# A change to a kernel

A Trainium2 kernel in raw Bass. Each change is traced through the code before it is run; then its result is given, and at the end why.

## The inputs

From the reference program:

~~~python
kernel_name = 'mk_xattn_seq_d4_seqx_r8_0dcd55'
~~~

The reference program's inputs, by name, type and shape:

~~~text
x: float32 [4, 256, 160]
ctx_2048: float32 [4, 256, 256]
fside_S_0: float32 [256]
L0_xattn_W_q: float32 [160, 160]
L0_xattn_W_k: float32 [256, 160]
L0_xattn_W_v: float32 [256, 160]
L0_xattn_W_k_ip: float32 [256, 160]
L0_xattn_W_v_ip: float32 [256, 160]
L0_xattn_W_out: float32 [160, 160]
L0_xattn_b_out: float32 [160]
L1_xattn_Wq: float32 [160, 160]
L1_xattn_Wk: float32 [256, 160]
L1_xattn_Wv: float32 [256, 160]
L1_xattn_Wk_ip: float32 [256, 160]
L1_xattn_Wv_ip: float32 [256, 160]
L1_xattn_Wout: float32 [160, 160]
L1_xattn_bout: float32 [160]
L2_xattn_Wq: float32 [160, 160]
L2_xattn_Wk: float32 [160, 256]
L2_xattn_Wv: float32 [160, 256]
L2_xattn_Wk_ip: float32 [160, 256]
L2_xattn_Wv_ip: float32 [160, 256]
L2_xattn_Wo: float32 [160, 160]
L2_xattn_bo: float32 [160]
L3_xattn_to_q_w: float32 [160, 160]
L3_xattn_to_k_w: float32 [256, 160]
L3_xattn_to_v_w: float32 [256, 160]
L3_xattn_to_k_object_w: float32 [256, 160]
L3_xattn_to_v_object_w: float32 [256, 160]
L3_xattn_to_k_others_w: float32 [256, 160]
L3_xattn_to_v_others_w: float32 [256, 160]
L3_xattn_to_k_ip_w: float32 [256, 160]
L3_xattn_to_v_ip_w: float32 [256, 160]
L3_xattn_to_out_w: float32 [160, 160]
L3_xattn_to_out_b: float32 [160]
~~~

## The kernel

This version passes the check below. Parts that the changes do not touch are left out, as marked.

~~~python
from contextlib import ExitStack
import concourse.bass as bass
from concourse import mybir
F32 = mybir.dt.float32
BF16 = mybir.dt.bfloat16
ACT = mybir.ActivationFunctionType
ALU = mybir.AluOpType
AX = mybir.AxisListType
P = 128
B, S, C, E, T = 4, 256, 160, 256, 256
H, D = 20, 8
NL = 4
SLOTS = NL * B
SCALE = float(D) ** -0.5
HALF = C // 2
QUADS = H // 4
NS = H // 2
NPROD = 6
ROWS = NPROD * D
QT = S // P
KT = T // P
EPS2 = 1e-24
SEGS = [
    [(0, 252), (252, 256)],
    [(0, 77), (77, 256)],
    [(0, 77), (77, 256)],
    [(0, 77), (77, 81), (81, 85), (85, 256)],
]
NTEXT = 77
PATTERN = [0, 1, 1, 2]
HROWS = [32, 32, 32, 64]
NIP0 = 4
def layer(s):
    return s // B
def batch(s):
    return s % B
def v_parts(l):
    segs = SEGS[l][:1] if l == 0 else SEGS[l]
    pairs = [(c, g) for c in range(KT) for g, (a, z) in enumerate(segs) if a < (c + 1) * P and z > c * P]
    return [pairs[i:i + 3] for i in range(0, len(pairs), 3)]
def t_rounds(l):
    units = H * HROWS[l] // P
    n = 3 if l < 3 else 4
    return [list(range(i, min(i + n, units))) for i in range(0, units, n)]
def score_quad(s, j):
    g = s * QUADS + j - 2
    return g // QUADS + 2, g % QUADS
AT_AT = {s: 8 if s < B else 12 if s == B else 6 for s in range(1, SLOTS + 1)}
def hops(s):
    at = [[] for _ in range(H)]
    ahead, next2, following, now, last = [x if 0 <= x < SLOTS else None for x in (s + 3, s + 2, s + 1, s, s - 1)]
    if last is not None:
        late = [("T", last, n, qt) for n in range(1, len(t_rounds(layer(last)))) for qt in range(QT)]
        for i, key in enumerate(late):
            at[i].append(key)
        at[AT_AT[s]].append(("AT", last))
        at[AT_AT[s] + 2].append(("OUT", last))
    if next2 is not None and layer(next2) == 1:
        at[2].append(("PT", next2))
        at[4].append(("SEM", next2))
        at[5].append(("SEMT", next2))
    if ahead is not None:
        at[3].append(("K", ahead))
        at[15 if s == B else 13].append(("Q", ahead))
        if layer(ahead) == 1:
            at[18].append(("FULL", ahead))
    if s == -1:
        at[9].append(("NORM", 0))
    if following is not None:
        for n in range(len(v_parts(layer(following)))):
            at[6 + 8 * n].append(("V", following, n))
        at[11].append(("M", following))
        if layer(following) == 0:
            at[10].append(("VIP", following, 0))
            at[12].append(("VIP", following, 1))
    if now is not None:
        at[16].append(("T", now, 0, 0))
        at[17].append(("T", now, 0, 1))
    return at
SPLIT_MAXIMA = 8
IP_NORMS, IP_ROOT, IP_LOGITS, IP_EXP, IP_WEIGHTS = 1, 3, 3, 5, 5
FIRST, LAST = -3, SLOTS
def hop_banks(s):
    return [5] if 0 <= s < B else [5, 6]
def score_banks(s):
    return [2, 3] if s < 2 * B else [2, 3, 7]
def exp_banks(s):
    return [0, 1, 7] if layer(s) == 1 else [0, 1]
class Plan:
    def __init__(self):
        self.hop, n, used = {}, 0, {5: 0, 6: 0}
        for s in range(FIRST, LAST + 1):
            for pos in hops(s):
                for key in pos:
                    bank = hop_banks(s)[n % len(hop_banks(s))]
                    self.hop[key] = (n, bank, used[bank])
                    used[bank] += 1
                    n += 1
        on6 = [(n, k, used) for k, (n, bank, used) in self.hop.items() if bank == 6]
        start = self.hop[("K", 3)][0]
        self.hops_on_6_before_text = sum(1 for n, _, _ in on6 if n < start)
        self.first_on_6_after_text = min((n, k) for n, k, _ in on6 if n > start)[1]
        self.unit, last, n = {}, {}, 0
        for a in range(SLOTS):
            for j in range(QUADS):
                for u in range(4):
                    banks = score_banks(a - 2 + (j + 2) // QUADS)
                    bank = banks[n % len(banks)]
                    self.unit[(a, j, u)] = (n, bank, last.get(bank))
                    last[bank] = n
                    n += 1
        self.st, last = {}, {}
        for n in range(SLOTS * H):
            banks = exp_banks(n // H)
            bank = banks[n % len(banks)]
            self.st[n] = (bank, last.get(bank))
            last[bank] = n
        self.st_on_7 = last[7]
        self.split, n = {}, 0
        for s in range(FIRST, LAST + 1):
            for pos in hops(s):
                for key in pos:
                    if key[0] in ("K", "Q"):
                        self.split[key] = n
                        n += 1
def program(nc, t):
    plan = Plan()
    with ExitStack() as ctx:
        def sb(name, shape, dt=F32):
            return ctx.enter_context(nc.sbuf_tensor(name, shape, dt))
        def sem(name):
            return ctx.enter_context(nc.semaphore(name))
        bank = [ctx.enter_context(nc.psum_tensor(f"bank{i}", [P, 512], F32)) for i in range(8)]
# ... lines 134 to 138 left out
        bo = sb("bo", [HALF, NL, 2])
        wk = [sb(f"wk{l}", [P, len(SEGS[l]), 2, C]) for l in range(NL)]
        wv = [sb(f"wv{l}", [P, len(SEGS[l]), 2, C]) for l in range(NL)]
        spatial = sb("spatial", [P, QT])
        segmask = sb("segmask", [P, 3, KT, 4])
# ... lines 144 to 155 left out
        probs = sb("probs", [P, 8, KT, S])
# ... lines 157 to 182 left out
        k_dram = nc.dram_tensor("k_dram", [SLOTS, 3, 2, HALF * T], BF16).ap()
        q_dram = nc.dram_tensor("q_dram", [SLOTS, 3, 2, HALF * S], BF16).ap()
        m_dram = nc.dram_tensor("m_dram", [SLOTS, 240, S], BF16).ap()
# ... lines 186 to 200 left out
        probs_ready = sem("probs_ready")
# ... lines 202 to 205 left out
        y_full = sem("y_full")
# ... lines 207 to 231 left out
        def heads_of(unit):
            return unit // 2, unit % 2
        def full_of(key):
            return plan.hop[key][0] + 1
        def hop_view(key):
            return bank[plan.hop[key][1]]
        def tr_view(l, key, units):
            r = HROWS[l]
            return hop_view(key)[:, 0:len(units) * P].rearrange("p (h r) -> p h r", r=r)
        def taken(eng, key):
            _, b, before = plan.hop[key]
            eng.wait_ge(hop_taken[b], before + 1)
        def last_values_hop(s):
            return ("V", s, len(v_parts(layer(s))) - 1)
        def st_count(s, h):
            return s * H + h + 1
        def quad_heads(j):
            return range(4 * j, 4 * j + 4)
        def k_dmas(s):
            return 8 if s < B or PATTERN[layer(s)] != PATTERN[layer(s) - 1] else 6
        def k_loaded_count(s):
            return 16 * sum(k_dmas(x) for x in range(batch(s), s + 1, B))
        @block.sync
        def _(sp):
            def load(dst, name, done):
                sp.dma_start(dst, t[name]).then_inc(done, 16)
            load(wk[0][:], "wk0", loaded_wk[0])
            sp.dma_start(ctxT[:, :, 0:T], t["ctxT"][:, :, 0:T]).then_inc(loaded_ctx[0], 16)
            load(wq[:], "wq", loaded_x)
            load(xT[:], "xT", loaded_x)
            def load_later(s):
# ... lines 263 to 272 left out
                if 0 <= s < NL - 1:
                    load(wk[s + 1][:], f"wk{s + 1}", loaded_wk[s + 1])
                    load(wv[s + 1][:], f"wv{s + 1}", loaded_w[s + 1])
            def stack(dst, src, order, done):
                for half in range(2):
                    for row, n, part, step in order:
                        a = src[part:part + (n if step else 1), half, :].rearrange("r (d x) -> r d x", d=D)
                        if not step and n > 1:
                            a = a.broadcast_to([n, D, NS * T])
                        sp.dma_start(dst[64 * half + row * D:64 * half + (row + n) * D, :], a).then_inc(done, 16)
            for s in range(FIRST, LAST):
                load_later(s)
                k = s + 3
                if k < SLOTS:
                    if k >= B:
                        sp.wait_ge(st_full, st_count(k - B, H - 1))
                    sp.wait_ge(split_ready, plan.split[("K", k)] + 1)
                    sp.dma_start(k_dram[k].rearrange("a h (p t) -> p (a h) t", p=HALF),
                                 ksplit[:].rearrange("p a h t -> p (a h) t")).then_inc(k_stored, 16)
# ... lines 292 to 317 left out
                if k < SLOTS:
                    sp.wait_ge(split_ready, plan.split[("Q", k)] + 1)
                    sp.dma_start(q_dram[k].rearrange("a h (p t) -> p (a h) t", p=HALF),
                                 qsplit[:].rearrange("p a h t -> p (a h) t")).then_inc(q_stored, 16)
# ... lines 322 to 329 left out
        def _(pe):
            mm = nc.tensor.matmul
            def begin(key):
                n, b, before = plan.hop[key]
                if before:
                    pe.wait_ge(hop_taken[b], before)
                if key == plan.first_on_6_after_text:
                    pe.wait_ge(y_free, B * H)
                return bank[b]
            def scores_for_max(a, j, u):
                qt, half = heads_of(u)
                n, b, last = plan.unit[(a, j, u)]
                if j == 0 and u == 0:
                    pe.wait_ge(k_loaded[batch(a)], k_loaded_count(a))
                    pe.wait_ge(q_loaded[batch(a)], 96 * (layer(a) + 1))
                if last is not None:
                    pe.wait_ge(s_free, last + 1)
                elif b == 7:
                    pe.wait_ge(probs_ready, plan.st_on_7 + 1)
                r0 = 64 * half
                out = bank[b]
                for i in range(2):
                    ins = mm(out[:, i * T:(i + 1) * T],
                             qstack[r0:r0 + ROWS, batch(a), 2 * j + i, qt * P:(qt + 1) * P],
                             kstack[r0:r0 + ROWS, batch(a), 2 * j + i, :],
                             start=True, stop=True)
                ins.then_inc(s_full, 1)
            def scores_for_exp(s, h):
                if h == 0:
                    pe.wait_ge(m_loaded[batch(s)], 32 * (layer(s) + 1))
                n = s * H + h
                b, last = plan.st[n]
                if last is not None:
                    pe.wait_ge(probs_ready, last + 1)
                elif b == 7:
                    pe.wait_ge(y_free, B * H)
                r0, rows = 64 * (h % 2), ROWS + 3 * len(SEGS[layer(s)])
                out = bank[b]
                for c in range(KT):
                    ins = mm(out[:, c * S:(c + 1) * S],
                             kstack[r0:r0 + rows, batch(s), h // 2, c * P:(c + 1) * P],
                             qstack[r0:r0 + rows, batch(s), h // 2, :],
                             start=True, stop=True)
                ins.then_inc(st_full, 1)
            def values_product(s, j):
                l = layer(s)
                rows, buf = HROWS[l], vals[PATTERN[l]]
                if j == 0:
                    pe.wait_ge(vals_marked, 2 if l == 3 else 1)
                    taken(pe, last_values_hop(s))
                pe.wait_ge(probs_ready, st_count(s, 4 * j + 3))
                n = s * QUADS + j
                if n:
                    pe.wait_ge(outT_ready, n)
                per = P // rows
                for g in range(4 // per):
                    for c in range(KT):
                        for i in range(per):
                            h = 4 * j + g * per + i
                            ins = mm(bank[4][i * rows:(i + 1) * rows, g * S:(g + 1) * S],
                                     buf[:, s % 2, c, h, :], probs[:, h % 8, c, :],
                                     start=(c == 0), stop=(c == 1))
                ins.then_inc(o_full, 1)
            def text_product(s, h):
                n = s * H + h
                if n >= 2:
                    pe.wait_ge(y_free, n - 1)
                elif n == 0:
                    pe.wait_ge(text_masked, 1)
                    pe.wait_ge(hop_taken[6], plan.hops_on_6_before_text)
                pe.wait_ge(probs_ready, st_count(s, h))
                out = bank[6 + n % 2]
                for qt in range(QT):
                    for c in range(KT):
                        ins = mm(out[:, qt * E:(qt + 1) * E], probs[:, h % 8, c, qt * P:(qt + 1) * P],
                                 text[:, KT * batch(s) + c, :], start=(c == 0), stop=(c == KT - 1))
                ins.then_inc(y_full, 1)
            def project(out, w, src, cols):
                for half in range(2):
                    for k in range(2):
                        ins = mm(out[0:HALF, half * cols:(half + 1) * cols], w[:, k, half * HALF:(half + 1) * HALF],
                                 src[:, k, :], start=(k == 0), stop=(k == 1))
                return ins
            def hop(key):
                kind, s = key[0], key[1]
                l, b = layer(s), batch(s)
                if kind == "NORM":
                    pe.wait_ge(ones_ready, 1)
                    pe.wait_ge(ipsq_ready, 1)
                    out = begin(key)
                    for e in range(2):
                        ins = mm(out[:, 0:B * NIP0], ones[:], ipsq[:, e].rearrange("p b n -> p (b n)"),
                                 start=(e == 0), stop=(e == 1))
                elif kind == "K":
                    if l == 0:
                        pe.wait_ge(loaded_ctx[b], 16)
                    if b == 0:
                        pe.wait_ge(loaded_wk[l], 16)
                    out = begin(key)
                    for half in range(2):
                        for g, (a, z) in enumerate(SEGS[l]):
                            for e in range(2):
                                ins = mm(out[0:HALF, half * T + a:half * T + z],
                                         wk[l][:, g, e, half * HALF:(half + 1) * HALF],
                                         ctxT[:, e, b * T + a:b * T + z], start=(e == 0), stop=(e == 1))
                elif kind == "Q":
                    if s == 0:
                        pe.wait_ge(loaded_x, 16 * 2)
                    if s >= B:
                        taken(pe, ("OUT", s - B))
                    out = begin(key)
                    ins = project(out, wq[:, l], xT[:, :, b * S:(b + 1) * S], S)
                elif kind == "M":
                    pe.wait_ge(maxsplit_ready, s + 1)
                    out = begin(key)[:].bitcast(BF16)
                    n = 3 * len(SEGS[l]) * H
                    for qt in range(QT):
                        flat = maxsplit[:, qt].rearrange("p a n -> p (a n)")
# ... lines 448 to 450 left out
                elif kind == "T":
# ... lines 452 to 456 left out
                    for i, u in enumerate(units):
                        ins = nc.tensor.transpose(out[:, i * P:(i + 1) * P], outT[:, u, qt * P:(qt + 1) * P],
                                                  ident[:])
                elif kind == "AT":
                    pe.wait_ge(attn_ready, s + 1)
                    out = begin(key)
# ... lines 463 to 470 left out
                elif kind == "V":
# ... lines 472 to 476 left out
                    for i, (c, g) in enumerate(v_parts(l)[key[2]]):
                        for e in range(2):
                            ins = mm(out[:, i * C:(i + 1) * C], ctxT[:, e, b * T + c * P:b * T + (c + 1) * P],
                                     wv[l][:, g, e, :], start=(e == 0), stop=(e == 1))
                    if l == 0:
                        for c in range(KT):
                            for e in range(2):
                                ins = mm(out[:, 2 * C + c * NIP0:2 * C + (c + 1) * NIP0],
                                         ctxT[:, e, b * T + c * P:b * T + (c + 1) * P],
                                         ctxT[:, e, (b + 1) * T - NIP0:(b + 1) * T], start=(e == 0), stop=(e == 1))
                elif kind == "VIP":
                    out = begin(key)
                    for i in range(3 if key[2] == 0 else 1):
                        col = (b + 1) * T - NIP0 + 3 * key[2] + i
                        for e in range(2):
                            ins = mm(out[:, i * C:(i + 1) * C], ctxT[:, e, col:col + 1].broadcast_to([P, P]),
                                     wv[0][:, 1, e, :], start=(e == 0), stop=(e == 1))
                elif kind == "FULL":
                    out = begin(key)
                    for e in range(2):
                        mm(out[0:NTEXT, 0:T - NTEXT], ctxT[:, e, b * T:b * T + NTEXT],
                           ctxT[:, e, b * T + NTEXT:(b + 1) * T], start=(e == 0), stop=(e == 1))
                    pe.wait_ge(full_ready, 2 * (b + 1))
                    for qt in range(QT):
                        for k in range(2):
                            ins = mm(out[:, 256 + qt * NTEXT:256 + (qt + 1) * NTEXT], qfull[:, k, qt * P:(qt + 1) * P],
                                     kfull[:, k, :], start=(k == 0), stop=(k == 1))
                elif kind == "PT":
                    pe.wait_ge(pfull_ready, b + 1)
                    out = begin(key)
                    for qt in range(QT):
                        ins = nc.tensor.transpose(out[0:NTEXT, qt * P:(qt + 1) * P], pfull[:, 1, qt, :], ident[:])
                elif kind == "SEM":
                    taken(pe, ("PT", s))
                    out = begin(key)
                    for qt in range(QT):
                        ins = mm(out[:, qt * T:(qt + 1) * T], pfullT[:, qt * P:(qt + 1) * P], textip[:],
                                 start=True, stop=True)
                elif kind == "SEMT":
                    out = begin(key)
                    for c in range(KT):
                        ins = mm(out[:, c * S:(c + 1) * S], textip[:, c * P:(c + 1) * P], pfullT[:],
                                 start=True, stop=True)
                ins.then_inc(hop_full, 1)
            for s in range(FIRST, LAST + 1):
                exp = 0 <= s < SLOTS
                for h, keys in enumerate(hops(s)):
                    j, u = divmod(h, 4)
                    a, k = score_quad(s, j)
                    if exp:
                        scores_for_exp(s, h)
                    if 0 <= a < SLOTS:
                        scores_for_max(a, k, u)
                    if exp and j:
                        if u == 1:
                            values_product(s, j - 1)
                        if layer(s) == 0:
                            text_product(s, h - 4)
                    for key in keys:
                        hop(key)
                if exp:
                    values_product(s, QUADS - 1)
                    if layer(s) == 0:
                        for h in quad_heads(QUADS - 1):
                            text_product(s, h)
        @block.scalar
        def _(act):
            def copy(out, in_, scale=None):
                if scale is None:
                    return nc.scalar.activation(out, in_, ACT.Copy)
                return nc.scalar.activation(out, in_, ACT.Copy, scale=scale)
            def exponentials(s, h):
                n = s * H + h
                if layer(s) == 1:
                    act.wait_ge(st_steered, n - B * H + 1)
                else:
                    act.wait_ge(st_full, n + 1)
                if n >= 8 and h % 4 == 0:
                    q = s * QUADS + h // 4
                    act.wait_ge(o_full, q - 1)
                    if q - 1 <= B * QUADS:
                        act.wait_ge(y_full, 4 * (q - 1))
                    elif q - 2 < B * QUADS:
                        act.wait_ge(y_full, B * H)
                nc.scalar.activation(probs[:, h % 8].rearrange("p c q -> p (c q)"), bank[plan.st[n][0]][:], ACT.Exp,
                                     scale=SCALE).then_inc(probs_ready, 1)
            def take_out(s, j):
                l = layer(s)
                n = s * QUADS + j
                per = 4 * HROWS[l] // P
                if j == 0 and s >= 1:
                    last = t_rounds(layer(s - 1))
                    act.wait_ge(hop_full, full_of(("T", s - 1, len(last) - 1, QT - 1)))
                act.wait_ge(o_full, n + 1)
                copy(outT[:, per * j:per * (j + 1), :],
                     bank[4][:, 0:per * S].rearrange("p (u q) -> p u q", u=per)).then_inc(outT_ready, 1)
            def square_norm(s, h):
                n = s * H + h
                if h == 0 and s >= 2:
                    act.wait_ge(attn_ready, s - 1)
                act.wait_ge(y_full, n + 1)
                for qt in range(QT):
                    y = bank[6 + n % 2][:, qt * E:(qt + 1) * E]
                    ins = nc.scalar.activation(y, y, ACT.Square, accum_out=norm2[:, s % 2, qt, h:h + 1])
                ins.then_inc(y_free, 1)
            def image_roots(s):
                act.wait_ge(norm_ready, s + 1)
                nc.scalar.activation(nrm[:, 3], nrm[:, 2], ACT.Sqrt).then_inc(root_ready, 1)
            def image_exponentials(s):
                act.wait_ge(fused_ready, s + 1)
                nc.scalar.activation(fused[:, 2], fused[:, 1], ACT.Exp, scale=SCALE).then_inc(fexp_ready, 1)
            def hop(key):
                kind, s = key[0], key[1]
                l, b = layer(s), batch(s)
                n, hb, _ = plan.hop[key]
                src = bank[hb]
                if kind == "NORM":
                    taken(act, key)
                    nc.scalar.activation(ipn[:, 1], ipn[:, 0], ACT.Sqrt).then_inc(root_ready, 1)
                elif kind in ("K", "Q"):
                    act.wait_ge(hop_full, n + 1)
                    dst, stored = (ksplit, k_stored) if kind == "K" else (qsplit, q_stored)
                    if s:
                        act.wait_ge(stored, 16 * s)
                    if l == 1:
                        if kind == "K":
                            if b:
                                act.wait_ge(hop_full, full_of(("FULL", s - 1)))
                            copy(kfull[:], src[0:HALF].rearrange("p (h t) -> p h t", h=2)[:, :, 0:NTEXT])\
                                .then_inc(full_ready, 1)
                        else:
                            copy(qfull[:].rearrange("p h q -> p (h q)"), src[0:HALF]).then_inc(full_ready, 1)
                    copy(dst[:, 0].rearrange("p h t -> p (h t)"), src[0:HALF]).then_inc(high_ready, 1)
                elif kind == "M":
                    act.wait_ge(hop_full, n + 1)
                    if s:
                        act.wait_ge(m_stored, 16 * s)
                    nblk = 3 * len(SEGS[l]) * H // 120
                    copy(maxT[:, 0:nblk].rearrange("p n q -> p (n q)"), src[:].bitcast(BF16)[0:120, 0:nblk * S])\
                        .then_inc(hop_taken[hb], 1)
                elif kind == "AT":
                    act.wait_ge(hop_full, n + 1)
                    copy(attnT[:].rearrange("p h q -> p (h q)"), src[0:HALF]).then_inc(hop_taken[hb], 1)
                elif kind == "V":
                    act.wait_ge(hop_full, n + 1)
                    buf = vals[PATTERN[l]]
                    if key[2] == 0:
                        act.wait_ge(vals_zeroed, 3 if l == 3 else 2)
                        if s >= 2:
                            act.wait_ge(o_full, (s - 1) * QUADS)
                    for i, (c, g) in enumerate(v_parts(l)[key[2]]):
                        ins = copy(buf[:, s % 2, c, :, 9 * g:9 * g + D],
                                   src[:, i * C:(i + 1) * C].rearrange("p (h d) -> p h d", h=H),
                                   segmask[:, PATTERN[l], c, g:g + 1])
                    if l == 0:
                        for c in range(KT):
                            ins = copy(buf[:, s % 2, c, :, 9:9 + NIP0],
                                       src[:, 2 * C + c * NIP0:2 * C + (c + 1) * NIP0].unsqueeze(1)
                                       .broadcast_to([P, H, NIP0]), segmask[:, 0, c, 0:1])
                    ins.then_inc(hop_taken[hb], 1)
                elif kind == "VIP":
                    act.wait_ge(hop_full, n + 1)
                    if s >= 2 and key[2] == 0:
                        act.wait_ge(attn_ready, s - 1)
                    m = 3 if key[2] == 0 else 1
                    copy(v_ip[:, s % 2, 3 * key[2]:3 * key[2] + m, :],
                         src[:, 0:m * C].rearrange("p (n c) -> p n c", n=m)).then_inc(hop_taken[hb], 1)
                elif kind == "FULL":
                    act.wait_ge(hop_full, n + 1)
                    if b:
                        act.wait_ge(hop_full, full_of(("SEMT", s - 1)))
                    copy(textip[:, NTEXT:T], src[0:NTEXT, 0:T - NTEXT]).then_inc(textip_ready, 1)
                    act.wait_ge(bias_ready, b + 1)
                    for qt in range(QT):
                        ins = nc.scalar.activation(pfull[:, 0, qt, :], src[:, 256 + qt * NTEXT:256 + (qt + 1) * NTEXT],
                                                   ACT.Exp, bias=fstat[:, 1, qt:qt + 1], scale=SCALE,
                                                   accum_out=fstat[:, 2, qt:qt + 1])
                    ins.then_inc(hop_taken[hb], 1)
                elif kind == "PT":
                    act.wait_ge(hop_full, n + 1)
                    copy(pfullT[:], src[0:NTEXT, 0:S]).then_inc(hop_taken[hb], 1)
                elif kind == "SEM":
                    act.wait_ge(hop_full, n + 1)
                    if b >= 2:
                        act.wait_ge(s_free, (s - 1) * 4 * QUADS)
                    copy(semq[:, s % 2], src[:], 0.5).then_inc(hop_taken[hb], 1)
                elif kind == "SEMT":
                    act.wait_ge(hop_full, n + 1)
                    if b == 3:
                        act.wait_ge(st_steered, st_count(s - 3 - B, H - 1))
                    copy(semk[:, s % 3], src[:], 0.5).then_inc(hop_taken[hb], 1)
            for s in range(FIRST, LAST + 1):
                exp = 0 <= s < SLOTS
                if s == -1:
                    act.wait_ge(loaded_const, 16 * 6)
                for h, keys in enumerate(hops(s)):
                    j, u = divmod(h, 4)
                    if exp:
                        exponentials(s, h)
                        if j:
                            if u == 1:
                                take_out(s, j - 1)
                            if layer(s) == 0:
                                square_norm(s, h - 4)
                    if h == IP_ROOT and s >= 1 and layer(s - 1) == 0:
                        image_roots(s - 1)
                    if h == IP_EXP and s >= 1 and layer(s - 1) == 0:
                        image_exponentials(s - 1)
                    for key in keys:
                        hop(key)
                if exp:
                    take_out(s, QUADS - 1)
                    if layer(s) == 0:
                        for h in quad_heads(QUADS - 1):
                            square_norm(s, h)
        @block.vector
        def _(dve):
            steps = [0]
            def link(ins):
                steps[0] += 1
                ins.then_inc(dve_step, 1)
                dve.wait_ge(dve_step, steps[0])
            tt, ts, stt = nc.vector.tensor_tensor, nc.vector.tensor_scalar, nc.vector.scalar_tensor_tensor
            def maxima(a, j, u):
                qt, half = heads_of(u)
                n, b, _ = plan.unit[(a, j, u)]
                l = layer(a)
                if j == 0 and u == 0 and a >= 2:
                    dve.wait_ge(maxsplit_ready, a - 1)
                dve.wait_ge(s_full, n + 1)
                src = bank[b][:].rearrange("p (s t) -> p s t", s=2)
                dst = negmax[:, a % 2, qt, 0:len(SEGS[l]) * H]\
                    .rearrange("p (g e s) -> p s g e", g=len(SEGS[l]), e=2)[:, 2 * j:2 * j + 2, :, half]
                if l == 1 and j == 0 and u == 0:
                    taken(dve, ("SEM", a))
                def take(g, z):
                    lo, hi = SEGS[l][g][0], SEGS[l][z - 1][1]
                    return nc.vector.tensor_reduce(
                        dst[:, :, g:z], src[:, :, lo:hi].rearrange("p s (g k) -> p s g k", g=z - g),
                        AX.X, ALU.max, negate=True)
# ... lines 717 to 731 left out
            def steer(s, h):
                n = s * H + h
                if h == 0:
                    taken(dve, ("SEMT", s))
                dve.wait_ge(st_full, n + 1)
                scores = bank[plan.st[n][0]][:]
                tt(scores, scores, semk[:, s % 3], ALU.add).then_inc(st_steered, 1)
            def wide(x):
                return x.unsqueeze(3).broadcast_to([P, QT, H, NIP0])
            def image_norms(s):
                dve.wait_ge(y_free, (s + 1) * H)
                link(tt(nrm[:, 0], norm2[:, s % 2], rsum[:, :, :, 0], ALU.mult))
                link(tt(nrm[:, 1], nrm[:, 0], rsum[:, :, :, 0], ALU.mult))
                nc.vector.tensor_scalar_max(nrm[:, 2], nrm[:, 1], EPS2).then_inc(norm_ready, 1)
            def image_logits(s):
                flat = fused[:].rearrange("p i q h n -> p i (q h) n")
                line = fused[:].rearrange("p i q h n -> p i (q h n)")
                dve.wait_ge(root_ready, s + 2)
                link(nc.vector.reciprocal(nrm[:, 0], nrm[:, 3]))
                link(tt(fused[:, 0], dots[:], wide(nrm[:, 0]), ALU.mult))
                link(tt(flat[:, 1], flat[:, 0], ipn[:, 2, batch(s)].unsqueeze(1).broadcast_to([P, QT * H, NIP0]),
                        ALU.mult))
                link(stt(line[:, 0], line[:, 1], 0.5 / SCALE,
                         s_ip[:, batch(s)].rearrange("p q h n -> p (q h n)"), ALU.mult, ALU.add))
                link(nc.vector.tensor_reduce(fsum[:, 0], fused[:, 0], AX.X, ALU.max))
                tt(fused[:, 1], fused[:, 0], wide(fsum[:, 0]), ALU.subtract).then_inc(fused_ready, 1)
            def image_weights(s):
                dve.wait_ge(fexp_ready, s + 1)
                link(nc.vector.tensor_reduce(fsum[:, 0], fused[:, 2], AX.X, ALU.add))
                link(nc.vector.reciprocal(fsum[:, 1], fsum[:, 0]))
                link(tt(fsum[:, 2], fsum[:, 1], spatial[:].unsqueeze(2).broadcast_to([P, QT, H]), ALU.mult))
                tt(fused[:, 0], fused[:, 2], wide(fsum[:, 2]), ALU.mult).then_inc(weights_ready, 1)
            def hop(key):
# ... lines 765 to 784 left out
                elif kind == "T":
# ... lines 786 to 792 left out
                    if rnd == 0 and qt == 0 and s:
                        dve.wait_ge(hop_full, full_of(("AT", s - 1)))
                    if l == 0:
                        link(nc.vector.reciprocal(rsum[:, qt, h0:h1, 0], view[:, :, D]))
# ... lines 797 to 822 left out
                elif kind == "FULL":
                    dve.wait_ge(textip_ready, b + 1)
                    link(nc.vector.tensor_reduce(fstat[:, 0], src[:, 256:256 + QT * NTEXT]
                                                 .rearrange("p (q t) -> p q t", q=QT), AX.X, ALU.max, negate=True))
                    ts(fstat[:, 1], fstat[:, 0], SCALE, None, ALU.mult).then_inc(bias_ready, 1)
                    taken(dve, key)
                    link(nc.vector.reciprocal(fstat[:, 3], fstat[:, 2]))
# ... lines 830 to 833 left out
            def mark_segments(zeroed, patterns):
                dve.wait_ge(vals_zeroed, zeroed)
                for pattern, segs in patterns:
                    for c in range(KT):
                        for g in range(segs):
                            ins = ts(vals[pattern][:, :, c, :, 9 * g + D],
                                     ones[:, 0:2 * H].rearrange("p (i h) -> p i h", i=2),
                                     segmask[:, pattern, c, g:g + 1], None, ALU.mult)
                ins.then_inc(vals_marked, 1)
# ... lines 843 to 848 left out
            for s in range(FIRST, LAST + 1):
# ... lines 850 to 853 left out
                if s == 0:
                    dve.wait_ge(loaded_text, 16)
                    odd = text[:].rearrange("p (b c) e -> p c b e", c=KT)[:, 1]
                    ts(odd, odd, segmask[:, 0, 1, 0:1], None, ALU.mult).then_inc(text_masked, 1)
                for h, keys in enumerate(at):
                    j, u = divmod(h, 4)
                    a, k = score_quad(s, j)
                    if 0 <= s < SLOTS and layer(s) == 1:
                        steer(s, h)
                    if 0 <= a < SLOTS:
                        maxima(a, k, u)
                    for key in keys:
                        hop(key)
                    if s >= 1 and layer(s - 1) == 0:
                        for step, done in ((IP_NORMS, image_norms), (IP_LOGITS, image_logits),
                                           (IP_WEIGHTS, image_weights)):
                            if h == step:
                                done(s - 1)
                if s == 7:
                    mark_segments(3, ((2, 4),))
        @block.gpsimd
        def _(pool):
            steps = [0]
            def link(ins):
                steps[0] += 1
                ins.then_inc(pool_step, 1)
                pool.wait_ge(pool_step, steps[0])
# ... lines 881 to 884 left out
            def lower_parts(key):
                kind, s = key[0], key[1]
                i = plan.split[key]
                pool.wait_ge(rest_ready, i + 1)
                parts = (ksplit if kind == "K" else qsplit)[:].rearrange("p a h t -> p a (h t)")
                nc.gpsimd.tensor_tensor(parts[:, 2], rest[:], parts[:, 1], ALU.subtract).then_inc(split_ready, 1)
            tt = nc.gpsimd.tensor_tensor
            def image_sum(s):
                pool.wait_ge(weights_ready, s + 1)
                taken(pool, ("VIP", s, 1))
                for qt in range(QT):
                    link(tt(ipprod[:].rearrange("p n (h d) -> p n h d", h=H),
                            v_ip[:, s % 2].rearrange("p n (h d) -> p n h d", h=H),
                            fused[:, 0, qt].rearrange("p h n -> p n h").unsqueeze(3).broadcast_to([P, NIP0, H, D]),
                            ALU.mult))
                    link(tt(ipprod[:, 0:2], ipprod[:, 0:2], ipprod[:, 2:4], ALU.add))
                    link(tt(ipprod[:, 0], ipprod[:, 0], ipprod[:, 1], ALU.add))
                    ins = tt(attn[:, qt], ipprod[:, 0], attn[:, qt], ALU.add)
                    if qt < QT - 1:
                        link(ins)
                ins.then_inc(attn_ready, 1)
            def split_maxima(a):
                n = len(SEGS[layer(a)]) * H
                pool.wait_ge(s_free, (a + 1) * 4 * QUADS)
                if a:
                    pool.wait_ge(hop_full, full_of(("M", a - 1)))
                src, left = negmax[:, a % 2, :, 0:n], maxrest[:, :, 0:n]
                flat = maxsplit[:].rearrange("p q a n -> p q (a n)")
                part = [flat[:, :, p * n:(p + 1) * n] for p in range(3)]
                link(nc.gpsimd.tensor_copy(part[0], src))
                link(nc.gpsimd.tensor_tensor(left, src, part[0], ALU.subtract))
                link(nc.gpsimd.tensor_copy(part[1], left))
                nc.gpsimd.tensor_tensor(part[2], left, part[1], ALU.subtract).then_inc(maxsplit_ready, 1)
            for s in range(FIRST, LAST + 1):
                image = s >= 1 and layer(s - 1) == 0
                for h, keys in enumerate(hops(s)):
                    for key in keys:
                        if key in plan.split:
                            lower_parts(key)
                    if image and h == IP_WEIGHTS:
                        image_sum(s - 1)
                    if h == SPLIT_MAXIMA and 0 <= s + 1 < SLOTS:
                        split_maxima(s + 1)
                if s == 6:
                    pool.wait_ge(o_full, B * QUADS)
                    nc.gpsimd.memset(vals_wide[:], 0.0).then_inc(vals_zeroed, 1)
def kernel(**inputs):
    import ml_dtypes
    import numpy as np
    import concourse.bacc as bacc
    from concourse.bass_utils import run_bass_kernel_spmd as run
    f = lambda name: np.asarray(inputs[name])
    def by_half(w):
        return w.reshape(w.shape[0], NS, 2, D).transpose(0, 2, 3, 1).reshape(w.shape[0], C)
    def rows(w):
        n = HALF if w.shape[0] == C else P
        return w.reshape(-1, n, w.shape[1]).transpose(1, 0, 2)
    names = [
        dict(q="L0_xattn_W_q", k=["L0_xattn_W_k", "L0_xattn_W_k_ip"], v=["L0_xattn_W_v", "L0_xattn_W_v_ip"],
             o="L0_xattn_W_out", b="L0_xattn_b_out"),
        dict(q="L1_xattn_Wq", k=["L1_xattn_Wk", "L1_xattn_Wk_ip"], v=["L1_xattn_Wv", "L1_xattn_Wv_ip"],
             o="L1_xattn_Wout", b="L1_xattn_bout"),
        dict(q="L2_xattn_Wq", k=["L2_xattn_Wk", "L2_xattn_Wk_ip"], v=["L2_xattn_Wv", "L2_xattn_Wv_ip"],
             o="L2_xattn_Wo", b="L2_xattn_bo"),
        dict(q="L3_xattn_to_q_w", k=[f"L3_xattn_to_k_{x}w" for x in ("", "object_", "others_", "ip_")],
             v=[f"L3_xattn_to_v_{x}w" for x in ("", "object_", "others_", "ip_")],
             o="L3_xattn_to_out_w", b="L3_xattn_to_out_b"),
    ]
    w = lambda l, name: f(name).T if l == 2 else f(name)
    arrays = {
        "xT": f("x").reshape(B * S, 2, HALF).transpose(2, 1, 0),
# ... lines 956 to 966 left out
    for l in (0, 1, 3):
        marks = np.zeros((len(SEGS[l]), T), np.float32)
        for g, (a, z) in enumerate(SEGS[l]):
            marks[g, a:z] = 1
            masks[:, PATTERN[l], :, g] = marks[g].reshape(KT, P).T
        arrays[f"marks{PATTERN[l]}"] = np.tile(marks, (3, NS)).astype(ml_dtypes.bfloat16)
# ... lines 973 to 977 left out
    t = {k[3:]: nc.dram_tensor(k, a.shape, mybir.dt.from_np(a.dtype), kind="ExternalInput").ap()
         for k, a in arrays.items()}
    t["out"] = nc.dram_tensor("out", (HALF, 2, B * S), F32, kind="ExternalOutput").ap()
    program(nc, t)
    r = run(nc, [arrays], core_ids=[0])
    return r.results[0]["out"].transpose(2, 1, 0).reshape(B, S, C)
~~~

## The check

Each version is built for the chip and then run in the instruction-level simulator with its race detector on. The run must end, and the outputs must be finite and agree with the reference within bounds. A version can fail by a data race, a semaphore race, a deadlock, NaN or inf, wrong values, a read of memory that it has not written, or a refusal by the build. The simulator fills memory that was never written with NaN and refuses most reads of bytes that still belong to an earlier tile.

## Change 1, to the kernel above

~~~diff
--- before.py
+++ after.py
@@ -45,40 +45,46 @@
 def score_quad(s, j):
     g = s * QUADS + j - 2
     return g // QUADS + 2, g % QUADS
-AT_AT = {s: 8 if s < B else 12 if s == B else 6 for s in range(1, SLOTS + 1)}
+def behind(s, h):
+    if h >= 4:
+        return (s, h - 4) if 0 <= s < SLOTS else None
+    return (s - 1, H + h - 4) if s >= 1 and s - 1 not in (B - 1, SLOTS - 1) else None
 def hops(s):
     at = [[] for _ in range(H)]
     ahead, next2, following, now, last = [x if 0 <= x < SLOTS else None for x in (s + 3, s + 2, s + 1, s, s - 1)]
+    def put(pos, *key):
+        at[pos].append(key)
+    if next2 is not None and layer(next2) == 1:
+        put(0, "PT", next2)
+        put(5, "SEM", next2)
+        put(6, "SEMT", next2)
     if last is not None:
         late = [("T", last, n, qt) for n in range(1, len(t_rounds(layer(last)))) for qt in range(QT)]
         for i, key in enumerate(late):
-            at[i].append(key)
-        at[AT_AT[s]].append(("AT", last))
-        at[AT_AT[s] + 2].append(("OUT", last))
-    if next2 is not None and layer(next2) == 1:
-        at[2].append(("PT", next2))
-        at[4].append(("SEM", next2))
-        at[5].append(("SEMT", next2))
+            put(3 + i, *key)
+        pos = (11 if s < B else 12) if layer(last) == 0 else 4 + len(late)
+        put(pos, "AT", last)
+        put(pos + 2, "OUT", last)
     if ahead is not None:
-        at[3].append(("K", ahead))
-        at[15 if s == B else 13].append(("Q", ahead))
+        put(1, "K", ahead)
+        put(15, "Q", ahead)
         if layer(ahead) == 1:
-            at[18].append(("FULL", ahead))
+            put(18, "FULL", ahead)
     if s == -1:
-        at[9].append(("NORM", 0))
+        put(9, "NORM", 0)
     if following is not None:
         for n in range(len(v_parts(layer(following)))):
-            at[6 + 8 * n].append(("V", following, n))
-        at[11].append(("M", following))
+            put(7 + 7 * n, "V", following, n)
+        put(10, "M", following)
         if layer(following) == 0:
-            at[10].append(("VIP", following, 0))
-            at[12].append(("VIP", following, 1))
+            put(12, "VIP", following, 0)
+            put(14, "VIP", following, 1)
     if now is not None:
-        at[16].append(("T", now, 0, 0))
-        at[17].append(("T", now, 0, 1))
+        put(16, "T", now, 0, 0)
+        put(17, "T", now, 0, 1)
     return at
 SPLIT_MAXIMA = 8
-IP_NORMS, IP_ROOT, IP_LOGITS, IP_EXP, IP_WEIGHTS = 1, 3, 3, 5, 5
+IP_NORMS, IP_ROOT, IP_LOGITS, IP_EXP, IP_WEIGHTS = 4, 6, 6, 8, 8
 FIRST, LAST = -3, SLOTS
 def hop_banks(s):
     return [5] if 0 <= s < B else [5, 6]
@@ -527,14 +533,15 @@
                         scores_for_exp(s, h)
                     if 0 <= a < SLOTS:
                         scores_for_max(a, k, u)
-                    if exp and j:
+                    done = behind(s, h)
+                    if done:
                         if u == 1:
-                            values_product(s, j - 1)
-                        if layer(s) == 0:
-                            text_product(s, h - 4)
+                            values_product(done[0], done[1] // 4)
+                        if layer(done[0]) == 0:
+                            text_product(*done)
                     for key in keys:
                         hop(key)
-                if exp:
+                if s in (B - 1, SLOTS - 1):
                     values_product(s, QUADS - 1)
                     if layer(s) == 0:
                         for h in quad_heads(QUADS - 1):
@@ -670,21 +677,22 @@
                 if s == -1:
                     act.wait_ge(loaded_const, 16 * 6)
                 for h, keys in enumerate(hops(s)):
-                    j, u = divmod(h, 4)
+                    u = h % 4
                     if exp:
                         exponentials(s, h)
-                        if j:
-                            if u == 1:
-                                take_out(s, j - 1)
-                            if layer(s) == 0:
-                                square_norm(s, h - 4)
+                    done = behind(s, h)
+                    if done:
+                        if u == 1:
+                            take_out(done[0], done[1] // 4)
+                        if layer(done[0]) == 0:
+                            square_norm(*done)
                     if h == IP_ROOT and s >= 1 and layer(s - 1) == 0:
                         image_roots(s - 1)
                     if h == IP_EXP and s >= 1 and layer(s - 1) == 0:
                         image_exponentials(s - 1)
                     for key in keys:
                         hop(key)
-                if exp:
+                if s in (B - 1, SLOTS - 1):
                     take_out(s, QUADS - 1)
                     if layer(s) == 0:
                         for h in quad_heads(QUADS - 1):
@@ -921,10 +929,10 @@
                     for key in keys:
                         if key in plan.split:
                             lower_parts(key)
+                    if h == SPLIT_MAXIMA and 0 <= s + 1 < SLOTS:
+                        split_maxima(s + 1)
                     if image and h == IP_WEIGHTS:
                         image_sum(s - 1)
-                    if h == SPLIT_MAXIMA and 0 <= s + 1 < SLOTS:
-                        split_maxima(s + 1)
                 if s == 6:
                     pool.wait_ge(o_full, B * QUADS)
                     nc.gpsimd.memset(vals_wide[:], 0.0).then_inc(vals_zeroed, 1)
~~~

### Trace

1. The diff, hunk by hunk.
   - `behind(s, h)` replaces the `AT_AT` table. It maps a position to the head four back, reaching into step s-1 for h < 4.
   - `hops` moves positions: PT 0, SEM 5, SEMT 6, K 1, Q 15, late T from 3, AT 11/12 or 4+len(late), V 7+7n, M 10, VIP 12/14. It touches PSUM banks 5 and 6, `hop_full`, `hop_taken` and the `Plan` numbering.
   - `IP_*` become 4, 6, 6, 8, 8.
   - The PE loop issues `values_product` and `text_product` through `behind`. The tail flush stays only for s in (3, 15). It reads `probs` and writes banks 4, 6 and 7.
   - The ACT loop does the same with `take_out` and `square_norm`.
   - The Pool loop puts `split_maxima` before `image_sum` at h = 8.

2. `behind` by hand. (0,0..3) gives None; (0,4) gives (0,0); (0,19) gives (0,15). (1,0..3) gives (0,16..19), with `u == 1` at h = 1 calling `values_product(0, 4)`. (4,0..3) and (16,0..3) give None, because steps 3 and 15 flush at their end. (16,4) gives None. Every head and quad is issued once, and PE and ACT use the same order. This closes for coverage.

3. Hop positions. Can AT pass its producer? For s = 1..3, T late is at 3 and 4, weights at 8 and AT at 11; PE's `attn_ready` wait is met by Pool at 8. Q(s+3) takes `("OUT", s - B)`, which is OUT of step s's `last`: position 14 at s = 4, with Q at 15. For a layer-3 `last`, late T runs 3..6, AT is 8 and OUT is 10, listed before M at 10. All positions are below 20, since V's second part is 14.
   K(3) is still the first hop of step 0, so `hops_on_6_before_text` counts only negative steps. Closed by these numbers.

4. `take_out(s, 0)` at h = 5 waits for `full_of(("T", s - 1, len(last) - 1, QT - 1))`. At s = 13 that transpose is PE's hop at h = 6, one position later. Does PE need ACT to get there? `scores_for_exp(13,6)` waits for `probs_ready` of head 4 (banks 0 and 1), which ACT has already issued. `values_product(13,0)` waits for `outT_ready` 65, given by `take_out(12,4)` at ACT h = 1. The printed waits form no cycle. DVE's T lines are partly left out.

5. The image chain at step s. `image_norms` at h = 4 waits for `y_free` s*20, whose last increment is `square_norm(s-1,19)` at ACT h = 3 (or the flush of step 3). Roots are at 6 before ACT's hops, logits at 6, exponentials and weights at 8. `norm2[:, s % 2]` is rewritten only after `attn_ready` s-1. Pool's `split_maxima(s+1)` needs units that finish at h = 7, so running it before `image_sum` blocks nothing. Closed.

6. SEM chain. PT(s+2) at 0 needs `pfull_ready`, from FULL at h = 18 of the step before. SEM at 5 takes PT. `maxima` takes SEM first at h = 8. SEMT(7) at step 5 waits for `st_steered` 20, reached during step 4. Closed.

7. Now the `probs` ring, whose reader moved across the step boundary. The buffer is `probs = sb("probs", [P, 8, KT, S])`, the slot is `h % 8`, and H = 20. Heads 16..19 use slots 0..3. Heads 0..3 of the next step also use slots 0..3. The ring therefore does not advance evenly: at a step boundary the slot distance is four heads, not eight. Who holds the write of head 0 back until heads 16..19 are consumed?

8. The guard is `act.wait_ge(o_full, q - 1)` and `act.wait_ge(y_full, 4 * (q - 1))`. For (1,0), n = 20 and q = 5, giving `o_full` >= 4 and `y_full` >= 16. Those cover quads 0..3, heads 0..15 of slot 0. Quad 4 of step 0 is product number 5, and its text products are numbers 17..20. The guard does not cover them.

9. In the old ACT order, `take_out(0, 4)` ran at the end of step 0 and waited for `o_full` 5, and `square_norm(0, 16..19)` waited for `y_full` 17..20. Both preceded `exponentials(1, 0)` in ACT's queue, and those waits supplied the missing order. The diff removes them from that place for every step but 3 and 15.

10. The new order at step 1, h = 0. PE issues `scores_for_exp(1,0)`, incrementing `st_full` to 21, then `scores_for_max`, then `text_product(0,16)`, which reads `probs[:, 0, ...]` after `probs_ready` 17. ACT issues `exponentials(1,0)` once `st_full` >= 21, `o_full` >= 4 and `y_full` >= 16, writing `probs[:, 0]`. `square_norm(0,16)` comes after that write on ACT.
    Does any wait order the write after the read? The reader's own completion is `y_full` 17, which the writer does not ask for. Does PE order them? The increment that releases ACT belongs to an earlier PE instruction than the read. Nothing closes it.

11. The values read is more exposed still. `values_product(0,4)` is issued at PE (1,1) after `scores_for_exp(1,1)`, waits for `probs_ready` 20 and `outT_ready` 4, and reads slots 0..3. `exponentials(1,0)` writes slot 0 under step 8's conditions, so it may be finished, running or not started. Heads 1..3 have no product guard at all, because `h % 4 == 0` is false. Head 1's write likewise has no order with the quad-4 read.

12. A middle trip: s = 5 to 6, q = 30, waits for `o_full` 29, which is product index 28 (step 5, quad 3). Quad 4 has index 29 and is issued at PE (6,1). `q - 1 = 29` exceeds 20, so no `y_full` wait applies. The same opening appears at every boundary except 3 to 4, where the flush remains. The Trainium skill's overview says the engines run in parallel with only semaphores between them, so program text on PE and ACT gives no order.

13. Ranking. The pair of ACT writing `probs[:, 0..3]` and PE reading the same slots for heads 16..19 is unordered on every schedule, first at the start of step 1. Replaced probabilities would also give wrong finite values at the end, but the race is met earlier and the detector is on. No earlier deadlock or build refusal was found. The forecast is a data race on `probs`.

Verdict before the run: it fails with a data race (chance of passing: 4 in 100).

### Result

The version failed with a data race.

~~~text
RaceCondition: Single-core race (core 0)
WRITE(probs) without proper synchronization with prior op READ(probs) which is PE instruction #337, but this WRITE is only synchronized with PE instructions through #334.
Prior Instruction I-976 :  PE Matmult wait:S[probs_ready]>=17 out=[dt.float32@bank6_set:[[512, 128], [1, 256]]] in=[dt.float32@text_set:[[2048, 128], [1, 256]], dt.float32@probs_set:[[4096, 128], [1, 128]]] start_tensor_calc=True stop_tensor_calc=False tile_size=(128, 128) tile_position=(0, 0) 
Current Instruction I-5071 : ACT Activation wait:S[y_full]>=16 out=[dt.float32@probs_set:[[4096, 128], [1, 512]]] in=[dt.float32@bank0_set:[[512, 128], [1, 512]], 0, 0.3535533905932738, 0] func=ActivationFunctionType.Exp  update:S[probs_ready]++1
~~~

## Trying a fix

Steps 10 and 11 found it: PE's `probs_ready` >= 17 marks `text_product(0, 16)`, and ACT's `y_full` >= 16 belongs to `exponentials(1, 0)`, one text product short. Heads 0..3 need the matching text product and the previous quad 4; one joint text wait would block `square_norm(0, 16)`.

~~~diff
--- before.py
+++ after.py
@@ -561,9 +561,11 @@
                 if n >= 8 and h % 4 == 0:
                     q = s * QUADS + h // 4
-                    act.wait_ge(o_full, q - 1)
+                    act.wait_ge(o_full, q if h == 0 else q - 1)
                     if q - 1 <= B * QUADS:
                         act.wait_ge(y_full, 4 * (q - 1))
                     elif q - 2 < B * QUADS:
                         act.wait_ge(y_full, B * H)
+                if 1 <= s < B and h < 4:
+                    act.wait_ge(y_full, n - 3)
                 nc.scalar.activation(probs[:, h % 8].rearrange("p c q -> p (c q)"), bank[plan.st[n][0]][:], ACT.Exp,
                                      scale=SCALE).then_inc(probs_ready, 1)
~~~

Head 0 now waits for `o_full` 5s, covering slots 0..3; heads 0..3 wait for `y_full` n - 3, their slot's last text read. The new risk is deadlock: PE issues the quad at (s,1) needing only ACT work of step s-1, and text heads 18 and 19 need `square_norm` 16 and 17, issued at ACT (s,0) and (s,1). No cycle appears. The moved hops' left-out lines could still hide a second fault. Chance of passing: 83 in 100.

The patched version passed the check.

The pass confirms the missing order: both added waits together close the pair in the simulator, and no second fault or deadlock appeared; the patched version was not run on a chip, and no run tested either wait alone. The patch cures the fault. It takes away running head 0's exponential ahead of the previous step's quad-4 product, which was itself part of the race; the hop positions and the deferred calls of change 1 stay. The slot index is another place to mend: with `(s * H + h) % 8` in the writer and both printed readers, each slot would return after eight heads, as the guard expects.

## Why change 1 failed

A write into a ring slot must be ordered after every last reader of that slot, here by its own guard or by an earlier wait in its queue. `H = 20` is no multiple of 8, so slots 0..3 return after four heads at a step boundary, which a guard sized for eight misses. Before change 1, each step's closing `take_out` and `square_norm` calls supplied that order in ACT's queue.

A chip could give wrong values: the Trainium skill's overview says engines synchronize only through semaphores, so PE could read step 1's probabilities as head 16's.

The trace in hindsight. The forecast was right. Steps 7 to 10 decided it, and the message names exactly step 10's pair. Step 11 is false in "Heads 1..3 have no product guard at all": ACT runs `take_out(0, 4)`, which waits for `o_full` 5, at h = 1, so the writes of heads 2 and 3 follow the quad-4 values read. Those two heads stay unordered only against `text_product(0, 18)` and `text_product(0, 19)`; head 1 is open to the values read as well. Step 8's "heads 0..15 of slot 0" should be heads 0..15 of step 0, and in step 1 it is `pos` in `hops`, not `behind`, that takes over from `AT_AT`. Step 4 rested partly on left-out T lines. The patched version keeps change 1's schedule, so its pass settles the deadlock and ordering doubts of steps 3 to 6 for that version in the simulator.

To carry over. When a consumer is deferred past a step boundary, check that the ring's slot index runs on across that boundary: if the index restarts at each step and the heads per step are not a multiple of the slots, a guard sized for the full ring is too short there, and the removed end-of-step waits may have been what covered it.
